# A change to a kernel

A Trainium2 kernel in raw Bass. Each change is traced through the code before it is run; then its result is given, and at the end why.

## The inputs

From the reference program:

~~~python
kernel_name = 'mk_xattn_seq_d1_seqx_r2_03d48e'
~~~

The reference program's inputs, by name, type and shape:

~~~text
x: float32 [4, 1024, 1024]
ctx_2048: float32 [4, 1601, 1024]
mask_Bx1xSxS2_ff0: float32 [4, 1, 1024, 1601]
L0_xattn_Wq: float32 [1024, 1024]
L0_xattn_bq: float32 [1024]
L0_xattn_Wk: float32 [1024, 256]
L0_xattn_bk: float32 [256]
L0_xattn_Wv: float32 [1024, 256]
L0_xattn_bv: float32 [256]
L0_xattn_Wo: float32 [1024, 1024]
L0_xattn_bo: float32 [1024]
L0_xattn_gamma: float32 [1024]
L0_xattn_beta: float32 [1024]
~~~

## The kernel

This version passes the check below. Parts that the changes do not touch are left out, as marked.

~~~python
from contextlib import ExitStack
import numpy as np
import concourse.bass as bass
from concourse import mybir
F32 = mybir.dt.float32
F32R = mybir.dt.float32r
ALU = mybir.AluOpType
ACT = mybir.ActivationFunctionType
P = 128
B, L, H = 4, 1024, 1024
S = 1601
NH, KVH, HD = 32, 8, 32
G = NH // KVH
KV = KVH * HD
KT = H // P
SCALE = float(HD) ** -0.5
# ... lines 17 to 26 stand in the diff
ST = -(-S // P)
SLAST = S - (ST - 1) * P
STACK = 3 * HD
SHIFT = STACK + 3
OQ = 256
MT = B * L // P
FMAX = 3.0e38
FAR = 1.0e37
SPAD = 1604
HALVES = ((0, 400, 400), (800, 1202, 402))
def xattn_program(nc, x, ctx_kv, mask, wq, bq, wk, bk, wv, bv, wo, bo, gamma, beta, out):
    x_flat = x.rearrange("b l h -> (b l) h")
    ctx_flat = ctx_kv.rearrange("b s h -> (b s) h")
# ... lines 40 to 46 stand in the diff
    r_dram = nc.dram_tensor("reciprocals", [NSTEP, G, LQ], F32, kind="Internal").ap()
    with ExitStack() as whole:
        ident = whole.enter_context(nc.sbuf_tensor("ident", [P, P], F32))
        mask_sum = whole.enter_context(nc.sbuf_tensor("mask_sum", [P, MT], F32))
        project(nc, x_flat, ctx_flat, mask_flat, wq, bq, wk, bk, wv, bv, q_dram, k_dram, v_dram, ident, mask_sum)
# ... lines 52 to 57 stand in the diff
        def sem(name):
            return held.enter_context(nc.semaphore(name))
# ... lines 60 to 114 stand in the diff
        full = [sb(f"full{i}", [P, XC]) for i in range(2)]
# ... lines 116 to 125 stand in the diff
        sum_done = sem("sum_done")
        sum_read = sem("sum_read")
        part_hi = sem("part_hi")
# ... lines 129 to 339 stand in the diff
    NROW = G * LQ // P
    LEAD = 6
    LAG = 2
    POOL = (0, 1, 3, 4, 6, 7, 9, 10)
    REST = tuple(st for st in range(ST) if st not in POOL)
    RINGS = (4, 2)
    SUMS_AT = 2
    PACE = [(1, 1, 0, 1) if st == SUMS_AT or (st - LAG) % ST in REST else (1, 0, 1, 0) for st in range(ST)]
    assert sum(map(sum, PACE)) == 2 * NROW
    MIXED_AT, DENOM_AT = 2, 3
    TURN_AT = 10
    NPOOL = len(POOL) - 1
    QB = 4
    NLT = LQ // P
    NB = L // LQ
    def ring(st):
        return (POOL, RINGS[0], 0) if st in POOL else (REST, RINGS[1], RINGS[0])
    def buffer(s, st):
        tiles, size, first = ring(st)
        return first + (s * len(tiles) + tiles.index(st)) % size
    def tile_before(s, st):
        tiles, size, _ = ring(st)
        n = s * len(tiles) + tiles.index(st) - size
        return n // len(tiles), tiles[n % len(tiles)]
    with ExitStack() as held:
        def sb(name, shape, dt=F32):
            return held.enter_context(nc.sbuf_tensor(name, shape, dt))
        def sem(name):
            return held.enter_context(nc.semaphore(name))
        q_sb = [sb(f"q_sb{i}", [SHIFT, G, LQ], F32R) for i in range(QB)]
        k_sb = [sb(f"k_sb{i}", [SHIFT, SPAD], F32R) for i in range(QB)]
        v_sb = [sb(f"v_sb{i}", [P, ST, HD]) for i in range(QB)]
        mask_max = sb("mask_max", [P, NLT, SPAD])
        mask_exp = sb("mask_exp", [P, NLT, S])
# ... lines 374 to 377 left out
        parts = sb("parts", [P, 3, NROW], F32R)
# ... lines 379 to 386 left out
        score = [held.enter_context(nc.psum_tensor(f"score{i}", [P, 2, 512], F32)) for i in range(2)]
        logit = [held.enter_context(nc.psum_tensor(f"logit{i}", [P, LQ], F32)) for i in range(2)]
        mixed = held.enter_context(nc.psum_tensor("mixed", [P, LQ], F32))
# ... lines 390 to 394 left out
        mask_in = [sem(f"mask_in{i}") for i in range(NLT)]
# ... lines 396 to 406 left out
        turn_done = sem("turn_done2")
# ... lines 408 to 410 left out
        exp_done = sem("exp_done")
# ... lines 412 to 417 left out
        mixed_stored = [sem(f"mixed_stored{i}") for i in range(2)]
        denom_stored = [sem(f"denom_stored{i}") for i in range(2)]
        LOGITS0, MIX0, MAX0 = QB * ST * G, QB * ST, 2 * NROW
        block = held.enter_context(nc.Block())
        @block.sync
        def _(sp):
            sp.wait_ge(flag_done, 1)
            any_mask = sp.value_load(flag[0:1, 0:1], min_val=0, max_val=1)
            def load_step(b, lq, n):
                a, j = b * NB + lq, n % QB
                step = a * KVH + n
                sp.wait_ge(logit_done, step * (ST * G) + ST * G)
                sp.sem_inc(sync_seen, 1)
                for r, part in enumerate((0, 1, 0)):
# ... lines 432 to 438 stand in the diff
                cols = slice(n * HD, (n + 1) * HD)
                sp.dma_start(v_sb[j][:, 0:ST - 1, :], v_dram[bass.ds(b * S, (ST - 1) * P), cols].rearrange("(t p) d -> p t d", p=P)).then_inc(v_in[j], 16)
                sp.dma_start(v_sb[j][0:SLAST, ST - 1, :], v_dram[bass.ds(b * S + (ST - 1) * P, SLAST), cols]).then_inc(v_in[j], 16)
            def load_mask(a, lt):
                sp.wait_ge(max_done, a * (2 * NROW * KVH) + 2 * G * (lt + 1))
                sp.sem_inc(sync_seen, 1)
                sp.dma_start(mask_max[:, lt, 0:S], mask_flat[bass.ds(a * LQ + lt * P, P), :]).then_inc(mask_in[lt], 16)
            def mask_landed(a, lt):
                sp.wait_ge(mask_in[lt], a * 16 + 16)
                sp.sem_inc(mask_ready[lt], KVH // QUAD)
            def load_mask_exp(a):
                with sp.If(any_mask > 0):
                    sp.wait_ge(logit_done, a * (KVH * ST * G) + LOGITS0)
                    sp.sem_inc(sync_seen, 1)
                    for lt in range(NLT):
                        sp.dma_start(mask_exp[:, lt, :], mask_flat[bass.ds(a * LQ + lt * P, P), :]).then_inc(mask_exp_in, 16)
            def shift(step, j):
                sp.wait_ge(turn_copied, step + 1)
                sp.sem_inc(sync_seen, 1)
# ... lines 458 to 460 left out
            def store(step, par):
                sp.wait_ge(mixed_copied, step + 1)
                sp.sem_inc(sync_seen, 1)
                sp.dma_start(a_dram[bass.ds(step, 1)].rearrange("a p l -> (a p) l"), mixed_sb[par][:]).then_inc(mixed_stored[par], 16)
                sp.wait_ge(denom_copied, step + 1)
                sp.sem_inc(sync_seen, 1)
                sp.dma_start(d_dram[bass.ds(step, 1)].rearrange("a h l -> (a h) l"), denom_sb[par][0:P:HD, :]).then_inc(denom_stored[par], 16)
            def batch(b, first=False, last=False):
                for lq in range(NB):
                    for n in range(KVH):
                        a = b * NB + lq
                        step = a * KVH + n
# ... lines 473 to 481 left out
                        final = last and lq == NB - 1
# ... lines 483 to 510 left out
        def _(pool):
# ... lines 512 to 514 left out
            for i, k in enumerate(k_sb):
                pool.wait_ge(const_done, 2 + 2 * i)
                nc.gpsimd.memset(k[0:STACK, S:SPAD].bitcast(F32), 0.0).then_inc(const_done, 1)
                pool.wait_ge(const_done, 3 + 2 * i)
                nc.gpsimd.memset(k[STACK:SHIFT, :].bitcast(F32), 1.0).then_inc(const_done, 1)
            def add(quad, s, n):
                step, st = quad * QUAD + s, POOL[n + 1]
                pool.wait_ge(exp_done, quad * (QUAD * ST * G) + (s * ST + st + 1) * G)
                if n == 0:
                    pool.wait_ge(denom_done, step + 1)
                    first = weights[buffer(s, POOL[0])]
                else:
                    pool.wait_ge(pool_added, step * NPOOL + n)
                    first = sum_pool[s % 2]
                nc.gpsimd.tensor_tensor(sum_pool[s % 2][:], first[:], weights[buffer(s, st)][:], ALU.add).then_inc(pool_added, 1)
            pool.wait_ge(flag_done, 1)
            any_mask = pool.value_load(flag[0:1, 0:1], min_val=0, max_val=1)
            with pool.Fori(0, NLQ) as a:
                with pool.If(any_mask > 0):
                    pool.wait_ge(mask_exp_in, a * (16 * NLT) + 16 * NLT)
                    pool.sem_inc(mask_exp_seen, 1)
                    nc.gpsimd.tensor_scalar(mask_exp[:], mask_exp[:], -FAR, None, ALU.max).then_inc(mask_exp_ready, KVH // QUAD)
                for q in range(KVH // QUAD):
                    for s in range(QUAD):
                        for n in range(NPOOL):
                            add(a * (KVH // QUAD) + q, s, n)
        @block.tensor
        def _(pe):
            pe.sem_inc(logit_done, LOGITS0)
            pe.sem_inc(mix_done, MIX0)
            pe.sem_inc(denom_done, 2)
            pe.wait_ge(const_done, 2 + 2 * QB)
            pe.wait_ge(count_done, 1)
            nc.tensor.matmul(denom[0:1, 0:1], count[:], ones[:, 0:1], start=True, stop=True).then_inc(total_done, 1)
            def scores(quad, m, j):
                buf, k = m // NROW % QB, m % NROW
                lt, h = k // G, k % G
                if k == 0 and j == 0:
                    pe.wait_ge(qk_in[buf], quad * 96 + 96 * (m // (NROW * QUAD) + 1))
                if not (isinstance(quad, int) and quad * QUAD * NROW + m == 0):
                    pe.wait_ge(max_done, quad * (2 * QUAD * NROW) + (2 * m + j - 1 + MAX0))
                s0, s1, w = HALVES[j]
                for c, start in enumerate((s0, s1)):
                    last = nc.tensor.matmul(score[j][:, c, 0:w], q_sb[buf][0:STACK, h, lt * P:(lt + 1) * P], k_sb[buf][0:STACK, start:start + w], start=True, stop=True)
                last.then_inc(score_done, 1)
            def turn(quad, s):
# ... lines 561 to 567 stand in the diff
                n = (s * ST + st) * G + h
                if st == 0 and h == 0:
                    pe.wait_ge(shift_in[s], quad * 48 + 48)
                    if masked:
                        pe.wait_ge(mask_exp_ready, quad + 1)
                if not (isinstance(quad, int) and quad == 0 and n < 2):
                    pe.wait_ge(exp_done, quad * (QUAD * ST * G) + (n - 1))
                if st == TURN_AT + 1 and h == 0:
                    step = quad * QUAD + s
                    pe.wait_ge(turn_copied, NSTEP if isinstance(step, int) and step == NSTEP - 1 else step + 2)
                w = min(P, S - st * P)
                keys = slice(st * P, st * P + w)
                bank = logit[h % 2]
                if masked:
                    for lt in range(NLT):
                        nc.tensor.matmul(bank[0:w, lt * P:(lt + 1) * P], mask_exp[:, lt, keys], ident[:], start=(lt == 0), stop=False, skip_group_check=True)
                nc.tensor.matmul(bank[0:w, :], k_sb[s][:, keys], q_sb[s][:, h, :], start=not masked, stop=True, skip_group_check=masked).then_inc(logit_done, 1)
            def sum_heads(out, lhs, rhs, w, start, stop, a=0, b=LQ):
                for h in range(G):
                    last = nc.tensor.matmul(out[h * HD:(h + 1) * HD, a:b], lhs, rhs[0:w, h, a:b], start=start, stop=stop, skip_group_check=b - a < LQ)
                return last
            def mix(quad, tile, a=0, b=LQ):
                s, st = tile // ST % QUAD, tile % ST
                if a == 0:
                    if st == 0:
                        pe.wait_ge(v_in[s], quad * 32 + 32)
                        if not (isinstance(quad, int) and quad * QUAD + s == 0):
                            pe.wait_ge(mixed_copied, quad * QUAD + s)
                    pe.wait_ge(exp_done, quad * (QUAD * ST * G) + (tile + 1) * G)
                w = min(P, S - st * P)
                last = sum_heads(mixed, v_sb[s][0:w, st, :], weights[buffer(s, st)], w, st == 0 and a == 0, st == ST - 1, a, b)
                if b == LQ:
                    last.then_inc(mix_done, 1)
            def total(quad, tile):
# ... lines 602 to 604 left out
                pe.wait_ge(exp_done, quad * (QUAD * ST * G) + (tile + 1) * G)
                w = min(P, S - st * P)
                sum_heads(denom, ones[0:w, :], weights[buffer(s, st)], w, st == REST[0], False)
            def denominators(step, par):
                pe.wait_ge(pool_added, step * NPOOL + NPOOL)
                sum_heads(denom, ones[:], sum_pool[par], P, False, True).then_inc(denom_done, 1)
# ... lines 611 to 656 left out
        def _(dve):
# ... lines 658 to 662 left out
            def maxima(quad, m, j):
# ... lines 664 to 672 left out
                s0, _, w = HALVES[j]
                half, whole = half_max[:, m % 2:m % 2 + 1], row_max[m // NROW % 2][:, h, lt:lt + 1]
# ... lines 675 to 708 left out
        def _(act):
# ... lines 710 to 712 left out
            def exponents(quad, s, st, h):
                n = (s * ST + st) * G + h
                before, old = tile_before(s, st)
# ... lines 716 to 754 left out
def output(nc, x_flat, wo, bo, gamma, beta, a_dram, d_dram, r_dram, out_flat):
    NT = OQ // P
    NOB = B * L // OQ
    with ExitStack() as held:
        def sb(name, shape, dt=F32):
            return held.enter_context(nc.sbuf_tensor(name, shape, dt))
        def sem(name):
            return held.enter_context(nc.semaphore(name))
# ... lines 763 to 776 left out
        acc = [held.enter_context(nc.psum_tensor(f"acc{i}", [P, 2, 512], F32)) for i in range(NT)]
        w_in, rows_in = sem("wo_in"), sem("rows_const_in")
        w_hi_done, w_lo_done = sem("wo_hi_done"), sem("wo_lo_done")
# ... lines 780 to 793 left out
        final = sem("final")
        stored = sem("out_stored")
        free = [sem(f"total_free{i}") for i in range(NT)]
        block = held.enter_context(nc.Block())
        @block.sync
        def _(sp):
            sp.dma_start(dens[:], d_dram.rearrange("a h l -> (a h l)").rearrange("(p n) -> p n", p=P)).then_inc(dens_in, 16)
            sp.dma_start(wo_raw[:], wo.rearrange("(t p) n -> p t n", p=P)).then_inc(w_in, 16)
            for row, src in ((bo_row, bo), (gamma_row, gamma), (beta_row, beta)):
                sp.dma_start(row[:], src.partition_broadcast(P)).then_inc(rows_in, 16)
            sp.wait_ge(dens_recip, 1)
            sp.dma_start(r_dram.rearrange("a h l -> (a h l)").rearrange("(p n) -> p n", p=P), dens[:]).then_inc(dens_out, 16)
            sp.wait_ge(dens_out, 16)
            def load_block(i, j):
                sp.wait_ge(a_lo_done, i * 2 + (j + 1))
                cols = slice(j * OQ, (j + 1) * OQ)
                sp.dma_start(a_in[j][:], a_dram[bass.ds(i * KVH, KVH), :, cols].rearrange("k p l -> p k l")).then_inc(a_landed[j], 16)
                for h in range(G):
                    sp.dma_start(r_in[j][h * HD:(h + 1) * HD], r_dram[bass.ds(i * KVH, KVH), h, cols].partition_broadcast(HD)).then_inc(a_landed[j], 16)
            def load_x(i, j):
                for t in range(NT):
                    sp.wait_ge(total_done, i * (2 * NT) + (j * NT + t + 1))
                    sp.dma_start(resid[t][:], x_flat[bass.ds(i * (2 * OQ) + (j * OQ + t * P), P), :]).then_inc(x_landed[t], 16)
            for j in range(2):
                load_block(0, j)
            with sp.Fori(0, NOB // 2 - 1) as i:
                for j in range(2):
                    load_x(i, j)
                    load_block(i + 1, j)
            for j in range(2):
                load_x(NOB // 2 - 1, j)
        @block.tensor
        def _(pe):
            pe.sem_inc(proj_done, 2 * NT)
            pe.wait_ge(w_lo_done, KVH)
            with pe.Fori(0, NOB // 2) as i:
                for j in range(2):
                    pe.wait_ge(a_lo_done, i * 2 + (j + 3))
                    for t in range(NT):
                        pe.wait_ge(total_done, i * (2 * NT) + (j * NT + t + 1))
                        cols = slice(t * P, (t + 1) * P)
                        for n in range(2):
                            out_cols = slice(n * 512, (n + 1) * 512)
                            terms = [(a, w, k) for a, w in ((a_hi[j], wo_hi), (a_lo[j], wo_hi), (a_hi[j], wo_lo)) for k in range(KVH)]
                            for m, (a, w, k) in enumerate(terms):
                                last = nc.tensor.matmul(acc[t][:, n, :], a[:, k, cols], w[:, k, out_cols], start=(m == 0), stop=(m == len(terms) - 1))
                        last.then_inc(proj_done, 1)
        @block.scalar
        def _(act):
            act.wait_ge(w_in, 16)
            for k in range(KVH):
                nc.scalar.copy(wo_hi[:, k, :], wo_raw[:, k, :]).then_inc(w_hi_done, 1)
            act.wait_ge(eps_done, 1)
            def split_hi(pair, j):
                act.wait_ge(normed_done, pair * 2 + (j + 1))
                act.wait_ge(proj_done, (pair * 2 + j) * NT + NT)
                nc.scalar.copy(a_hi[j][:], a_in[j][:]).then_inc(a_hi_done, 1)
            def deviations(pair, j):
                for t in range(NT):
                    act.wait_ge(chain, ((pair * 2 + j) * NT + (t + 1)) * 3)
                    nc.scalar.activation(spread[t][:, 0:1], moments[t][:, 1:2], ACT.Sqrt, bias=eps[:]).then_inc(std_done, 1)
            split_hi(0, 0)
            with act.Fori(0, NOB // 2 - 1) as i:
                split_hi(i, 1)
                deviations(i, 0)
                split_hi(i + 1, 0)
                deviations(i, 1)
            split_hi(NOB // 2 - 1, 1)
            deviations(NOB // 2 - 1, 0)
            deviations(NOB // 2 - 1, 1)
# ... lines 864 to 875 left out
            def split_lo(i, j):
                dve.wait_ge(a_hi_done, i * 2 + (j + 1))
                nc.vector.tensor_tensor(a_lo[j][:], a_in[j][:], a_hi[j][:].bitcast(F32), ALU.subtract).then_inc(a_lo_done, 1)
# ... lines 879 to 911 left out
        def _(pool):
            nc.gpsimd.memset(eps[:], EPS).then_inc(eps_done, 1)
            for t in range(NT):
                pool.sem_inc(free[t], 1)
            pool.wait_ge(rows_in, 48)
            def add_bias(i, j, t):
                pool.wait_ge(x_landed[t], i * 32 + (j * 16 + 16))
                nc.gpsimd.tensor_tensor(resid[t][:], resid[t][:], bo_row[:], ALU.add).then_inc(resid_done, 1)
            with pool.Fori(0, NOB // 2) as i:
                for j in range(2):
                    for t in range(NT):
                        add_bias(i, j, t)
                    for t in range(NT):
                        n = i * (2 * NT) + (j * NT + t)
                        pool.wait_ge(scaled, n * 2 + 2)
                        nc.gpsimd.tensor_tensor(total[t][:], total[t][:], beta_row[:], ALU.add).then_inc(final, 1)
                        pool.wait_ge(final, n + 1)
                        pool.dma_start(out_flat[bass.ds(i * (2 * OQ) + (j * OQ + t * P), P), :], total[t][:]).then_inc(stored, 16)
                        pool.wait_ge(stored, n * 16 + 16)
                        pool.sem_inc(free[t], 1)
# ... lines 932 to 945 left out
~~~

## The check

Each version is built for the chip and then run in the instruction-level simulator with its race detector on. The run must end, and the outputs must be finite and agree with the reference within bounds. A version can fail by a data race, a semaphore race, a deadlock, NaN or inf, wrong values, a read of memory that it has not written, or a refusal by the build. The simulator fills memory that was never written with NaN and refuses most reads of bytes that still belong to an earlier tile.

## Change 1, to the kernel above

~~~diff
--- before.py
+++ after.py
@@ -17,10 +17,7 @@
 EPS = 1e-6
 XC = 512
 NXC = B * L // XC
-CC = 402
-CSTART = (0, 400, 800, S - CC)
-NCC = len(CSTART)
-VSUB = (0, 128, 256, CC - P)
+NCC = -(-B * S // XC)
 LQ = 512
 NLQ = B * L // LQ
 NSTEP = NLQ * KVH
@@ -40,7 +37,7 @@
     mask_flat = mask.rearrange("b o l s -> (b o l) s")
     out_flat = out.rearrange("b l h -> (b l) h")
     q_dram = nc.dram_tensor("q_parts", [NLQ, KVH, 2, P, LQ], F32, kind="Internal").ap()
-    k_dram = nc.dram_tensor("k_parts", [B, 2, KV, S], F32, kind="Internal").ap()
+    k_dram = nc.dram_tensor("k_parts", [2, KV, B * S], F32, kind="Internal").ap()
     v_dram = nc.dram_tensor("v_rows", [B * S, KV], F32, kind="Internal").ap()
     a_dram = nc.dram_tensor("weighted", [NSTEP, P, LQ], F32, kind="Internal").ap()
     d_dram = nc.dram_tensor("denominators", [NSTEP, G, LQ], F32, kind="Internal").ap()
@@ -52,6 +49,34 @@
         attend(nc, mask_flat, q_dram, k_dram, v_dram, a_dram, d_dram, ident, mask_sum)
         output(nc, x_flat, wo, bo, gamma, beta, a_dram, d_dram, r_dram, out_flat)
 def project(nc, x_flat, ctx_flat, mask_flat, wq, bq, wk, bk, wv, bv, q_dram, k_dram, v_dram, ident, mask_sum):
+    XG, KG = KT, KV // P
+    CG = KG + XC // P
+    BESIDE = {"x": [(t,) for t in range(KT)], "ctx": [(0, 1), (2, 3), (4,), (5,), (6,), (7,)]}
+    HALF = H // 2
+    MPC = MT // NXC
+    def chunk(kind, c):
+        return c if kind == "ctx" else c + NCC
+    def sums(kind, c):
+        return c * CG if kind == "ctx" else c * XG + NCC * CG
+    def parts(kind, c):
+        return c * KG if kind == "ctx" else c * XG + NCC * KG
+    def start(c):
+        return B * S - XC if isinstance(c, int) and c == NCC - 1 else c * XC
+    def bank(kind, par, g):
+        return ((par * CG if kind == "ctx" else NCC * CG) + g) % 4
+    def final(kind, c):
+        return kind == "x" and isinstance(c, int) and c == NXC - 1
+    def all_chunks(engine, step):
+        with engine.Fori(0, NCC // 2 - 1) as i:
+            for par in range(2):
+                step("ctx", i * 2 + par, par)
+        for c in range(NCC - 3, NCC):
+            step("ctx", c, c % 2)
+        with engine.Fori(0, NXC // 2 - 1) as i:
+            for par in range(2):
+                step("x", i * 2 + par, (par + NCC) % 2)
+        for c in range(NXC - 2, NXC):
+            step("x", c, (c + NCC) % 2)
     with ExitStack() as held:
         def sb(name, shape, dt=F32):
             return held.enter_context(nc.sbuf_tensor(name, shape, dt))
@@ -60,55 +85,9 @@
         wq_hi, wq_lo = sb("wq_hi", [P, KT, H], F32R), sb("wq_lo", [P, KT, H], F32R)
         wk_hi, wk_lo = sb("wk_hi", [P, KT, KV], F32R), sb("wk_lo", [P, KT, KV], F32R)
         wv_hi, wv_lo = sb("wv_hi", [P, KT, KV], F32R), sb("wv_lo", [P, KT, KV], F32R)
-        bq_col, bk_col = sb("bq_col", [P, KT]), sb("bk_col", [P, KV // P])
+        bq_col, bk_col = sb("bq_col", [P, KT]), sb("bk_col", [P, KG])
         bq_scaled = sb("bq_scaled", [P, KT])
         bv_row = sb("bv_row", [P, KV])
-        with ExitStack() as staging:
-            w_raw = staging.enter_context(nc.sbuf_tensor("w_raw", [P, KT, H], F32))
-            kv_raw = staging.enter_context(nc.sbuf_tensor("kv_raw", [P, 2, KT, KV], F32))
-            wq_in, wk_in, wv_in, bias_in = (staging.enter_context(nc.semaphore(n)) for n in ("wq_in", "wk_in", "wv_in", "bias_in"))
-            w_hi_done, w_lo_done = (staging.enter_context(nc.semaphore(n)) for n in ("w_hi_done", "w_lo_done"))
-            ident_zero, ident_done = (staging.enter_context(nc.semaphore(n)) for n in ("ident_zero", "ident_done"))
-            parts = (
-                (wq_in, w_raw[:], wq_hi, wq_lo),
-                (wk_in, kv_raw[:, 0], wk_hi, wk_lo),
-                (wv_in, kv_raw[:, 1], wv_hi, wv_lo),
-            )
-            block = staging.enter_context(nc.Block())
-            @block.sync
-            def _(sp):
-                sp.dma_start(w_raw[:], wq.rearrange("(t p) n -> p t n", p=P)).then_inc(wq_in, 16)
-                sp.dma_start(kv_raw[:, 0], wk.rearrange("(t p) n -> p t n", p=P)).then_inc(wk_in, 16)
-                sp.dma_start(kv_raw[:, 1], wv.rearrange("(t p) n -> p t n", p=P)).then_inc(wv_in, 16)
-                with nc.allow_non_contiguous_dma(reason="biases by column"):
-                    sp.dma_start(bq_col[:], bq.rearrange("(c p) -> p c", p=P)).then_inc(bias_in, 16)
-                    sp.dma_start(bk_col[:], bk.rearrange("(c p) -> p c", p=P)).then_inc(bias_in, 16)
-                sp.dma_start(bv_row[:], bv.partition_broadcast(P)).then_inc(bias_in, 16)
-            @block.scalar
-            def _(act):
-                for raw_in, raw, hi, _ in parts:
-                    act.wait_ge(raw_in, 16)
-                    for t in range(KT):
-                        nc.scalar.copy(hi[:, t, :], raw[:, t, :]).then_inc(w_hi_done, 1)
-            @block.vector
-            def _(dve):
-                n = 0
-                for _, raw, hi, lo in parts:
-                    for t in range(KT):
-                        n += 1
-                        dve.wait_ge(w_hi_done, n)
-                        nc.vector.tensor_tensor(lo[:, t, :], raw[:, t, :], hi[:, t, :].bitcast(F32), ALU.subtract).then_inc(w_lo_done, 1)
-                dve.wait_ge(bias_in, 48)
-                nc.vector.tensor_scalar(bq_scaled[:], bq_col[:], SCALE, None, ALU.mult).then_inc(w_lo_done, 1)
-                dve.wait_ge(w_lo_done, 3 * KT + 1)
-            @block.gpsimd
-            def _(pool):
-                nc.gpsimd.memset(ident[:], 0.0).then_inc(ident_zero, 1)
-                pool.wait_ge(ident_zero, 1)
-                nc.gpsimd.affine_select(out=ident[:], in_=ident[:], compare_op=ALU.not_equal, fill=1.0, base=0,
-                                        pattern=[[-1, P]], channel_multiplier=1).then_inc(ident_done, 1)
-                pool.wait_ge(ident_done, 1)
-        MPC = MT // (B * NCC)
         rows = sb("rows", [P, XC // P, H])
         t_hi = [sb(f"t_hi{i}", [P, KT, XC], F32R) for i in range(2)]
         t_lo = [sb(f"t_lo{i}", [P, KT, XC], F32R) for i in range(2)]
@@ -116,10 +95,21 @@
         o_hi = [sb(f"o_hi{i}", [P, XC], F32R) for i in range(2)]
         o_lo = [sb(f"o_lo{i}", [P, XC], F32R) for i in range(2)]
         v_out = [sb(f"v_out{i}", [P, KV]) for i in range(2)]
-        mask_tile = [sb(f"mask_tile{i}", [P, S]) for i in range(MPC)]
+        landing = sb("landing", [P, 2 * S])
+        LAND = 2 * S // H
         turned = [held.enter_context(nc.psum_tensor(f"turned{i}", [P, XC], F32)) for i in range(2)]
         summed = [held.enter_context(nc.psum_tensor(f"summed{i}", [P, XC], F32)) for i in range(4)]
-        rows_in = sem("rows_in")
+        w_pieces = [(w.rearrange("(t p) n -> p t n", p=P)[:, t:t + n], hi[:, t:t + n, :], lo[:, t:t + n, :])
+                    for w, hi, lo, n in ((wk, wk_hi, wk_lo, H // KV), (wv, wv_hi, wv_lo, H // KV), (wq, wq_hi, wq_lo, 1))
+                    for t in range(0, KT, n)]
+        KVW = 2 * KT * KV // H
+        W_RUNS = (range(KVW), range(KVW, KVW + 3), range(KVW + 3, KVW + 6), range(KVW + 6, len(w_pieces)))
+        w_in = [sem(f"w_in{i}") for i in range(LAND)]
+        w_hi_done, w_lo_done = sem("w_hi_done"), sem("w_lo_done")
+        bias_in = sem("bias_in")
+        bias_done = sem("bias_done")
+        ident_zero, ident_done = sem("ident_zero"), sem("ident_done")
+        rows_in = [sem(f"rows_in{i}") for i in range(2)]
         turn_done = sem("turn_done")
         hi_done = sem("hi_done")
         lo_done = sem("lo_done")
@@ -129,211 +119,214 @@
         part_lo = sem("part_lo")
         part_stored = sem("part_stored")
         v_stored = sem("v_stored")
-        mask_in = sem("mask_tile_in")
+        mask_in = [sem(f"mask_tile_in{i}") for i in range(2)]
         mask_summed = sem("mask_summed")
         mask_seen = sem("mask_seen")
         part_free = [sem(f"part_free{i}") for i in range(2)]
         v_free = [sem(f"v_free{i}") for i in range(2)]
-        XG, CG = KT, KV // P + len(VSUB)
-        NX_SLICE, NX_SUM, NX_PART = NXC * KT, NXC * XG, NXC * XG // 2
-        def slices(kind, c):
-            return c * KT if kind == "x" else c * KT + NX_SLICE
-        def sums(kind, c):
-            return c * XG if kind == "x" else c * CG + NX_SUM
-        def landed(kind, c):
-            return c * 16 + 16 if kind == "x" else c * 32 + (16 * NXC + 32)
-        def width(kind):
-            return XC if kind == "x" else CC
         block = held.enter_context(nc.Block())
         @block.sync
         def _(sp):
-            def load_x(c):
-                sp.dma_start(rows[:], x_flat[bass.ds(c * XC, XC), :].rearrange("(t p) h -> p t h", p=P)).then_inc(rows_in, 16)
-            load_x(0)
-            with sp.Fori(1, NXC) as c:
-                sp.wait_ge(turn_done, c * KT)
-                load_x(c)
-            with sp.Fori(0, B) as b:
-                for n, start in enumerate(CSTART):
-                    sp.wait_ge(turn_done, b * (NCC * KT) + (NX_SLICE + n * KT))
-                    sp.dma_start(rows[:, 0:3, :], ctx_flat[bass.ds(b * S + start, 3 * P), :].rearrange("(t p) h -> p t h", p=P)).then_inc(rows_in, 16)
-                    sp.dma_start(rows[0:CC - 3 * P, 3, :], ctx_flat[bass.ds(b * S + (start + 3 * P), CC - 3 * P), :]).then_inc(rows_in, 16)
+            def load(kind, c, half):
+                u = chunk(kind, c)
+                if not (isinstance(u, int) and u == 0):
+                    sp.wait_ge(turn_done, u * KT + (half - 1) * KT // 2)
+                src, first = (ctx_flat, start(c)) if kind == "ctx" else (x_flat, c * XC)
+                cols = slice(half * HALF, (half + 1) * HALF)
+                sp.dma_start(rows[:, :, cols], src[bass.ds(first, XC), cols].rearrange("(t p) h -> p t h", p=P)).then_inc(rows_in[half], 16)
+            def load_mask(c, j):
+                tile = c * MPC + j
+                sp.wait_ge(mask_summed, tile + 1)
+                sp.dma_start(landing[:, j % 2 * S:(j % 2 + 1) * S], mask_flat[bass.ds(tile * P, P), :]).then_inc(mask_in[j % 2], 16)
+            def step(kind, c, par):
+                following = ("x", 0) if isinstance(c, int) and (kind, c) == ("ctx", NCC - 1) else (kind, c + 1)
+                for half in range(2):
+                    if kind == "x":
+                        for j in ((0, 1, 2), (3,))[half]:
+                            load_mask(c, j)
+                    if not final(kind, c):
+                        load(*following, half)
+            for half in range(2):
+                load("ctx", 0, half)
+            with nc.allow_non_contiguous_dma(reason="biases by column"):
+                sp.dma_start(bq_col[:], bq.rearrange("(c p) -> p c", p=P)).then_inc(bias_in, 16)
+                sp.dma_start(bk_col[:], bk.rearrange("(c p) -> p c", p=P)).then_inc(bias_in, 16)
+            sp.dma_start(bv_row[:], bv.partition_broadcast(P)).then_inc(bias_in, 16)
+            all_chunks(sp, step)
         @block.tensor
         def _(pe):
-            pe.sem_inc(sum_done, 2 * XG)
-            def turn(kind, c):
-                n0 = slices(kind, c)
-                pe.wait_ge(rows_in, landed(kind, c))
-                for t in range(KT):
-                    pe.wait_ge(lo_done, n0 + (t + 1))
-                    for at in range(0, width(kind), P):
-                        w = min(P, width(kind) - at)
-                        last = nc.tensor.transpose(turned[t % 2][:, at:at + w], rows[0:w, at // P, t * P:(t + 1) * P], ident[0:w, 0:w])
-                    last.then_inc(turn_done, 1)
+            pe.sem_inc(sum_done, 1)
+            pe.wait_ge(ident_done, 1)
+            def turn(u, t):
+                if t % (KT // 2) == 0:
+                    pe.wait_ge(rows_in[t // (KT // 2)], u * 16 + 16)
+                pe.wait_ge(lo_done, u * KT + (t + 1))
+                for a in range(XC // P):
+                    last = nc.tensor.transpose(turned[t % 2][:, a * P:(a + 1) * P], rows[:, a, t * P:(t + 1) * P], ident[:])
+                last.then_inc(turn_done, 1)
             def three(acc, pairs):
-                n = 0
-                for lhs, rhs in pairs:
+                for n, (lhs, rhs) in enumerate(pairs):
                     last = nc.tensor.matmul(acc, lhs, rhs, start=(n == 0), stop=(n == len(pairs) - 1))
-                    n += 1
                 last.then_inc(sum_done, 1)
-            def multiply(kind, c, par):
-                n0, g = sums(kind, c), 0
-                off = 0 if kind == "x" else par * CG
-                pe.wait_ge(lo_done, slices(kind, c) + (KT + 2))
+            def step(kind, c, par):
+                u = chunk(kind, c)
                 hi, lo = t_hi[par], t_lo[par]
-                w_hi, w_lo, tiles = (wq_hi, wq_lo, KT) if kind == "x" else (wk_hi, wk_lo, KV // P)
-                for ct in range(tiles):
-                    pe.wait_ge(sum_read, n0 + (g + 1))
-                    cols = slice(ct * P, (ct + 1) * P)
-                    three(summed[(off + g) % 4][:, 0:width(kind)],
-                          [(w[:, t, cols], m[:, t, 0:width(kind)]) for w, m in ((w_hi, hi), (w_hi, lo), (w_lo, hi)) for t in range(KT)])
-                    g += 1
-                if kind == "ctx":
-                    for v0 in VSUB:
-                        pe.wait_ge(sum_read, n0 + (g + 1))
-                        three(summed[(off + g) % 4][:, 0:KV],
-                              [(m[:, t, v0:v0 + P], w[:, t, :]) for m, w in ((hi, wv_hi), (lo, wv_hi), (hi, wv_lo)) for t in range(KT)])
-                        g += 1
-            turn("x", 0)
+                for g, beside in enumerate(BESIDE[kind]):
+                    if not final(kind, c):
+                        for t in beside:
+                            turn(u + 1, t)
+                    if g == 0:
+                        pe.wait_ge(lo_done, u * KT + (KT + 2))
+                    pe.wait_ge(sum_read, sums(kind, c) + (g + 1))
+                    acc = summed[bank(kind, par, g)]
+                    if kind == "x" or g < KG:
+                        w_hi, w_lo = (wq_hi, wq_lo) if kind == "x" else (wk_hi, wk_lo)
+                        cols = slice(g * P, (g + 1) * P)
+                        three(acc[:], [(w[:, t, cols], m[:, t, :]) for w, m in ((w_hi, hi), (w_hi, lo), (w_lo, hi)) for t in range(KT)])
+                    else:
+                        cols = slice((g - KG) * P, (g - KG + 1) * P)
+                        three(acc[:, 0:KV], [(m[:, t, cols], w[:, t, :]) for m, w in ((hi, wv_hi), (lo, wv_hi), (hi, wv_lo)) for t in range(KT)])
+            for t in range(KT):
+                turn(0, t)
+            pe.wait_ge(w_lo_done, KVW)
+            with pe.Fori(0, NCC // 2 - 1) as i:
+                for par in range(2):
+                    step("ctx", i * 2 + par, par)
+            for c in range(NCC - 3, NCC):
+                step("ctx", c, c % 2)
+            pe.wait_ge(w_lo_done, KVW + KT)
             with pe.Fori(0, NXC // 2 - 1) as i:
                 for par in range(2):
-                    turn("x", i * 2 + (par + 1))
-                    multiply("x", i * 2 + par, par)
-            turn("x", NXC - 1)
-            multiply("x", NXC - 2, 0)
-            turn("ctx", 0)
-            multiply("x", NXC - 1, 1)
-            with pe.Fori(0, B * NCC // 2 - 1) as i:
-                for par in range(2):
-                    turn("ctx", i * 2 + (par + 1))
-                    multiply("ctx", i * 2 + par, par)
-            turn("ctx", B * NCC - 1)
-            multiply("ctx", B * NCC - 2, 0)
-            multiply("ctx", B * NCC - 1, 1)
+                    step("x", i * 2 + par, (par + NCC) % 2)
+            for c in range(NXC - 2, NXC):
+                step("x", c, (c + NCC) % 2)
         @block.scalar
         def _(act):
-            def split_hi(kind, c, par):
-                n0 = slices(kind, c)
-                before = c * XG + XG if kind == "x" else (c + 9) * XG if isinstance(c, int) and c < 2 else c * CG + (NX_SUM + 2 * XG - CG)
-                act.wait_ge(sum_done, before)
-                for t in range(KT):
-                    act.wait_ge(turn_done, n0 + (t + 1))
-                    nc.scalar.copy(t_hi[par][:, t, 0:width(kind)], turned[t % 2][:, 0:width(kind)]).then_inc(hi_done, 1)
-            def parts_hi(kind, c, par):
-                n0 = sums(kind, c) + 2 * XG
-                off = 0 if kind == "x" else par * CG
-                if kind == "ctx":
-                    if not (isinstance(c, int) and c == 0):
-                        act.wait_ge(mask_summed, c * MPC)
-                    for j in range(MPC):
-                        act.dma_start(mask_tile[j][:], mask_flat[bass.ds(c * (MPC * P) + j * P, P), :]).then_inc(mask_in, 16)
-                for g in range(KT if kind == "x" else KV // P):
-                    act.wait_ge(sum_done, n0 + (g + 1))
-                    seq = c * (XG // 2) + g // 2 if kind == "x" else c + NX_PART
-                    act.wait_ge(part_free[g % 2], seq + 1)
-                    acc = summed[(off + g) % 4][:, 0:width(kind)]
-                    if kind == "x":
-                        ins = nc.scalar.activation(o_hi[g % 2][:, 0:XC], acc, ACT.Identity, bias=bq_scaled[:, g:g + 1], scale=SCALE)
-                    else:
-                        ins = nc.scalar.activation(o_hi[g % 2][:, 0:CC], acc, ACT.Identity, bias=bk_col[:, g:g + 1])
-                    ins.then_inc(part_hi, 1)
-            split_hi("x", 0, 0)
-            with act.Fori(0, NXC // 2 - 1) as i:
-                for par in range(2):
-                    split_hi("x", i * 2 + (par + 1), 1 - par)
-                    parts_hi("x", i * 2 + par, par)
-            split_hi("x", NXC - 1, 1)
-            parts_hi("x", NXC - 2, 0)
-            split_hi("ctx", 0, 0)
-            parts_hi("x", NXC - 1, 1)
-            split_hi("ctx", 1, 1)
-            parts_hi("ctx", 0, 0)
-            with act.Fori(0, B * NCC // 2 - 1) as i:
-                split_hi("ctx", i * 2 + 2, 0)
-                parts_hi("ctx", i * 2 + 1, 1)
-                split_hi("ctx", i * 2 + 3, 1)
-                parts_hi("ctx", i * 2 + 2, 0)
-            parts_hi("ctx", B * NCC - 1, 1)
+            def landed(n):
+                hi = w_pieces[n][1]
+                return landing[:, n % LAND * H:(n % LAND + 1) * H].rearrange("p (t n) -> p t n", t=hi.shape[1])
+            def load_weights(pieces):
+                for n in pieces:
+                    if n >= LAND:
+                        act.wait_ge(w_lo_done, n - LAND + 1)
+                    act.dma_start(landed(n), w_pieces[n][0]).then_inc(w_in[n % LAND], 16)
+            def split_weights_hi(pieces):
+                for n in pieces:
+                    act.wait_ge(w_in[n % LAND], n // LAND * 16 + 16)
+                    nc.scalar.copy(w_pieces[n][1], landed(n)).then_inc(w_hi_done, 1)
+            load_weights(range(LAND))
+            def split_hi(u, t, par):
+                act.wait_ge(turn_done, u * KT + (t + 1))
+                nc.scalar.copy(t_hi[par][:, t, :], turned[t % 2][:]).then_inc(hi_done, 1)
+            def step(kind, c, par):
+                u, n0 = chunk(kind, c), sums(kind, c)
+                act.wait_ge(sum_done, n0 + 1)
+                for g, beside in enumerate(BESIDE[kind]):
+                    if not final(kind, c):
+                        for t in beside:
+                            split_hi(u + 1, t, 1 - par)
+                    if kind == "ctx" and isinstance(c, int) and g == 2:
+                        split_weights_hi(W_RUNS[c - NCC + 4])
+                    if kind == "x" or g < KG:
+                        act.wait_ge(sum_done, n0 + (g + 2))
+                        act.wait_ge(part_free[g % 2], c + 1 if kind == "ctx" else c * (XG // 2) + (NCC + g // 2 + 1))
+                        acc = summed[bank(kind, par, g)][:]
+                        if kind == "x":
+                            ins = nc.scalar.activation(o_hi[g % 2][:], acc, ACT.Identity, bias=bq_scaled[:, g:g + 1], scale=SCALE)
+                        else:
+                            ins = nc.scalar.activation(o_hi[g % 2][:], acc, ACT.Identity, bias=bk_col[:, g:g + 1])
+                        ins.then_inc(part_hi, 1)
+                if kind == "ctx" and isinstance(c, int) and c < NCC - 1:
+                    load_weights(W_RUNS[c - NCC + 5])
+            for t in range(KT):
+                split_hi(0, t, 0)
+            split_weights_hi(range(KVW - LAND))
+            load_weights(range(LAND, KVW))
+            split_weights_hi(range(KVW - LAND, KVW))
+            load_weights(W_RUNS[1])
+            act.wait_ge(bias_in, 48)
+            act.wait_ge(bias_done, 1)
+            all_chunks(act, step)
         @block.vector
         def _(dve):
             dve.sem_inc(lo_done, 2)
             dve.sem_inc(sum_read, 4)
-            def split_lo(kind, c, par):
-                n0 = slices(kind, c)
-                for t in range(KT):
-                    dve.wait_ge(hi_done, n0 + (t + 1))
-                    w = width(kind)
-                    nc.vector.tensor_tensor(t_lo[par][:, t, 0:w], turned[t % 2][:, 0:w], t_hi[par][:, t, 0:w].bitcast(F32), ALU.subtract).then_inc(lo_done, 1)
-            def parts_lo(kind, c, par):
-                n0 = sums(kind, c)
-                p0 = c * XG if kind == "x" else c * (KV // P) + NXC * XG
-                off = 0 if kind == "x" else par * CG
-                w, tiles = (XC, KT) if kind == "x" else (CC, KV // P)
-                for g in range(tiles):
-                    dve.wait_ge(part_hi, p0 + (g + 1))
-                    acc = summed[(off + g) % 4][:, 0:w]
-                    if kind == "x":
-                        ins = nc.vector.tensor_scalar(full[g % 2][:, 0:w], acc, SCALE, bq_scaled[:, g:g + 1], ALU.mult, ALU.add)
+            dve.sem_inc(mask_summed, 2)
+            def split_lo(u, t, par):
+                dve.wait_ge(hi_done, u * KT + (t + 1))
+                nc.vector.tensor_tensor(t_lo[par][:, t, :], turned[t % 2][:], t_hi[par][:, t, :].bitcast(F32), ALU.subtract).then_inc(lo_done, 1)
+            def split_weights_lo(pieces):
+                for n in pieces:
+                    _, hi, lo = w_pieces[n]
+                    dve.wait_ge(w_hi_done, n + 1)
+                    raw = landing[:, n % LAND * H:(n % LAND + 1) * H].rearrange("p (t n) -> p t n", t=hi.shape[1])
+                    nc.vector.tensor_tensor(lo, raw, hi.bitcast(F32), ALU.subtract).then_inc(w_lo_done, 1)
+            def sum_mask(c, j):
+                dve.wait_ge(mask_in[j % 2], c * (8 * MPC) + (j // 2 + 1) * 16)
+                dve.sem_inc(mask_seen, 1)
+                nc.vector.tensor_reduce(mask_sum[:, bass.ds(c * MPC + j, 1)], landing[:, j % 2 * S:(j % 2 + 1) * S], mybir.AxisListType.X, ALU.add,
+                                        apply_absolute_value=True).then_inc(mask_summed, 1)
+            def step(kind, c, par):
+                u, n0 = chunk(kind, c), sums(kind, c)
+                for g, beside in enumerate(BESIDE[kind]):
+                    if not final(kind, c):
+                        for t in beside:
+                            split_lo(u + 1, t, 1 - par)
+                    if kind == "ctx" and isinstance(c, int) and g == 2:
+                        split_weights_lo(W_RUNS[c - NCC + 4])
+                    acc = summed[bank(kind, par, g)]
+                    if kind == "x" or g < KG:
+                        dve.wait_ge(part_hi, parts(kind, c) + (g + 1))
+                        if kind == "x":
+                            ins = nc.vector.tensor_scalar(full[g % 2][:], acc[:], SCALE, bq_scaled[:, g:g + 1], ALU.mult, ALU.add)
+                        else:
+                            ins = nc.vector.tensor_scalar(full[g % 2][:], acc[:], bk_col[:, g:g + 1], None, ALU.add)
+                        ins.then_inc(sum_read, 1)
+                        dve.wait_ge(sum_read, n0 + (g + 5))
+                        nc.vector.tensor_tensor(o_lo[g % 2][:], full[g % 2][:], o_hi[g % 2][:].bitcast(F32), ALU.subtract).then_inc(part_lo, 1)
                     else:
-                        ins = nc.vector.tensor_scalar(full[g % 2][:, 0:w], acc, bk_col[:, g:g + 1], None, ALU.add)
-                    ins.then_inc(sum_read, 1)
-                    dve.wait_ge(sum_read, n0 + (g + 5))
-                    nc.vector.tensor_tensor(o_lo[g % 2][:, 0:w], full[g % 2][:, 0:w], o_hi[g % 2][:, 0:w].bitcast(F32), ALU.subtract).then_inc(part_lo, 1)
-                if kind == "ctx":
-                    for j in range(len(VSUB)):
-                        g = tiles + j
-                        dve.wait_ge(sum_done, n0 + (g + 1 + 2 * XG))
-                        dve.wait_ge(v_free[j % 2], c * 2 + (j // 2 + 1))
-                        nc.vector.tensor_tensor(v_out[j % 2][:], summed[(off + g) % 4][:, 0:KV], bv_row[:], ALU.add).then_inc(sum_read, 1)
-                    dve.wait_ge(mask_in, c * (16 * MPC) + 16 * MPC)
-                    dve.sem_inc(mask_seen, MPC)
-                    for j in range(MPC):
-                        nc.vector.tensor_reduce(mask_sum[:, bass.ds(c * MPC + j, 1)], mask_tile[j][:], mybir.AxisListType.X, ALU.add, apply_absolute_value=True).then_inc(mask_summed, 1)
-            split_lo("x", 0, 0)
-            with dve.Fori(0, NXC // 2 - 1) as i:
-                for par in range(2):
-                    split_lo("x", i * 2 + (par + 1), 1 - par)
-                    parts_lo("x", i * 2 + par, par)
-            split_lo("x", NXC - 1, 1)
-            parts_lo("x", NXC - 2, 0)
-            split_lo("ctx", 0, 0)
-            parts_lo("x", NXC - 1, 1)
-            with dve.Fori(0, B * NCC // 2 - 1) as i:
-                for par in range(2):
-                    split_lo("ctx", i * 2 + (par + 1), 1 - par)
-                    parts_lo("ctx", i * 2 + par, par)
-            split_lo("ctx", B * NCC - 1, 1)
-            parts_lo("ctx", B * NCC - 2, 0)
-            parts_lo("ctx", B * NCC - 1, 1)
-            dve.wait_ge(mask_summed, MT)
+                        j = g - KG
+                        dve.wait_ge(sum_done, n0 + (g + 2))
+                        dve.wait_ge(v_free[j % 2], c * (XC // P // 2) + (j // 2 + 1))
+                        nc.vector.tensor_tensor(v_out[j % 2][:], acc[:, 0:KV], bv_row[:], ALU.add).then_inc(sum_read, 1)
+                    if kind == "x" and g % 2:
+                        sum_mask(c, g // 2)
+            for t in range(KT):
+                split_lo(0, t, 0)
+            split_weights_lo(W_RUNS[0])
+            dve.wait_ge(bias_in, 48)
+            nc.vector.tensor_scalar(bq_scaled[:], bq_col[:], SCALE, None, ALU.mult).then_inc(bias_done, 1)
+            dve.wait_ge(bias_done, 1)
+            all_chunks(dve, step)
+            dve.wait_ge(mask_summed, 2 + MT)
         @block.gpsimd
         def _(pool):
+            nc.gpsimd.memset(ident[:], 0.0).then_inc(ident_zero, 1)
+            pool.wait_ge(ident_zero, 1)
+            nc.gpsimd.affine_select(out=ident[:], in_=ident[:], compare_op=ALU.not_equal, fill=1.0, base=0,
+                                    pattern=[[-1, P]], channel_multiplier=1).then_inc(ident_done, 1)
             for i in range(2):
                 pool.sem_inc(part_free[i], 1)
                 pool.sem_inc(v_free[i], 1)
-            with pool.Fori(0, NXC) as c:
-                for g in range(KT):
-                    pool.wait_ge(part_lo, c * XG + (g + 1))
+            def step(kind, c, par):
+                p0 = parts(kind, c)
+                for g in range(XG if kind == "x" else KG):
+                    pool.wait_ge(part_lo, p0 + (g + 1))
                     for n, part in enumerate((o_hi, o_lo)):
-                        dst = q_dram[bass.ds(c, 1), g, n].rearrange("a p l -> (a p) l")
+                        if kind == "x":
+                            dst = q_dram[bass.ds(c, 1), g, n].rearrange("a p l -> (a p) l")
+                        else:
+                            dst = k_dram[n, g * P:(g + 1) * P, bass.ds(start(c), XC)]
                         pool.dma_start(dst, part[g % 2][:].bitcast(F32)).then_inc(part_stored, 16)
-                    pool.wait_ge(part_stored, c * (32 * XG) + 32 * (g + 1))
+                    pool.wait_ge(part_stored, p0 * 32 + 32 * (g + 1))
                     pool.sem_inc(part_free[g % 2], 1)
-            with pool.Fori(0, B) as b:
-                for n, start in enumerate(CSTART):
-                    for g in range(KV // P):
-                        seq = NXC * XG + n * (KV // P) + g + 1
-                        pool.wait_ge(part_lo, b * (NCC * KV // P) + seq)
-                        for m, part in enumerate((o_hi, o_lo)):
-                            dst = k_dram[bass.ds(b, 1), m, g * P:(g + 1) * P, start:start + CC].rearrange("b p s -> (b p) s")
-                            pool.dma_start(dst, part[g % 2][:, 0:CC].bitcast(F32)).then_inc(part_stored, 16)
-                        pool.wait_ge(part_stored, b * (32 * NCC * KV // P) + 32 * seq)
-                        pool.sem_inc(part_free[g % 2], 1)
-                    for j, v0 in enumerate(VSUB):
-                        pool.wait_ge(sum_read, b * (NCC * CG) + (NX_SUM + n * CG + KV // P + j + 1 + 4))
-                        pool.dma_start(v_dram[bass.ds(b * S + (start + v0), P), :], v_out[j % 2][:]).then_inc(v_stored, 16)
-                        pool.wait_ge(v_stored, b * (16 * NCC * len(VSUB)) + 16 * (n * len(VSUB) + j + 1))
+                if kind == "ctx":
+                    for j in range(XC // P):
+                        pool.wait_ge(sum_read, sums(kind, c) + (KG + j + 1 + 4))
+                        pool.dma_start(v_dram[bass.ds(start(c) + j * P, P), :], v_out[j % 2][:]).then_inc(v_stored, 16)
+                        pool.wait_ge(v_stored, c * (16 * XC // P) + 16 * (j + 1))
                         pool.sem_inc(v_free[j % 2], 1)
+            all_chunks(pool, step)
 def attend(nc, mask_flat, q_dram, k_dram, v_dram, a_dram, d_dram, ident, mask_sum):
     QUAD = 4
     NQUAD = NSTEP // QUAD
@@ -432,7 +425,7 @@
                     src = q_dram[bass.ds(a, 1), n, part].rearrange("a (h d) l -> (a d) h l", d=HD)
                     sp.dma_start(q_sb[j][r * HD:(r + 1) * HD].bitcast(F32), src).then_inc(qk_in[j], 16)
                 for r, part in enumerate((0, 0, 1)):
-                    src = k_dram[bass.ds(b, 1), part, n * HD:(n + 1) * HD, :].rearrange("b d s -> (b d) s")
+                    src = k_dram[part, n * HD:(n + 1) * HD, bass.ds(b * S, S)]
                     sp.dma_start(k_sb[j][r * HD:(r + 1) * HD, 0:S].bitcast(F32), src).then_inc(qk_in[j], 16)
                 sp.wait_ge(mix_done, step * ST + ST)
                 sp.sem_inc(sync_seen, 1)
@@ -561,7 +554,7 @@
                 step = quad * QUAD + s
                 pe.wait_ge(rest_done, step * 4 + 4)
                 if not (isinstance(step, int) and step == 0):
-                    pe.wait_ge(exp_done, quad * (QUAD * ST * G) + ((s - 1) * ST + TURN_AT + 1) * G)
+                    pe.wait_ge(exp_done, quad * (QUAD * ST * G) + (((s - 1) * ST + TURN_AT) * G + 3))
                 pe.sem_inc(parts_seen, 1)
                 nc.tensor.transpose(logit[0][0:3 * NROW, 0:P], parts[:].bitcast(F32).rearrange("p a r -> p (a r)"), ident[:]).then_inc(turn_done, 1)
             def logits(quad, s, st, h, masked):
~~~

### Trace

1. Hunks in order.
- Constants: `CC`, `CSTART` and `VSUB` go. `NCC = -(-6404 // 512)` = 13.
- `k_dram` becomes `[2, KV, B*S]`.
- `project` gains helpers: KG=2, CG=6, XG=8, MPC=4, and the order becomes ctx first, then x.
- The staging block (w_raw, kv_raw, its own Block) goes. Weights now pass through `landing` `[P, 3202]` inside the main block. `mask_tile` goes, and masks also land in `landing`.
- Semaphores become `w_in[3]`, `rows_in[2]`, `mask_in[2]`, `bias_done` and others.
- All five engine streams of `project` are rewritten.
- `attend`: the k load source is flat, and `turn` waits for a lower `exp_done`.

2. Space. Weights take 65536 + 32768 = 98304 bytes. Biases 1096 give 99400; `rows` 16384 gives 115784; t_hi/t_lo 65536 give 181320; full/o_hi/o_lo 12288 give 193608; v_out 2048 gives 195656; landing 12808 gives 208464; ident and mask_sum 640 give 209104. The Trainium skill's SBUF page gives about 208 KiB usable. The old version had two mask tiles of 6404 bytes, the same 12808, beside the same resident buffers. It fits, with about 3,700 bytes left.

3. Chunk coverage. `all_chunks` runs ctx c = 0..9 in `Fori(0, 5)`, then 10, 11, 12; x c = 0..5 in `Fori(0, 3)`, then 6, 7. The last ctx start is 5892, overlapping chunk 11 (5632..6143). Do the two DRAM writes collide? Pool waits `part_stored` to `p0 * 32 + 32 * (g + 1)` and `v_stored` after each store, so chunk 12's writes follow the landed ones and carry the same rows.

4. Rows. Chunk u, half h, waits `turn_done >= u*8 + (h-1)*4`. For u=1 this is 4 and 8: turns 0..3 read columns 0..511, turns 4..7 the rest. For x chunk 0, u=13, the thresholds are 100 and 104. PE waits `rows_in[half] >= u*16+16` per half, one DMA per half per chunk, and the next DMA comes only after turns that passed that wait. The counts close.

5. Turned and t buffers. `turn` waits `lo_done >= u*8+t+1` with 2 preset, so split_lo two turns earlier has finished. ACT waits `sum_done >= n0+1` before refilling `t_hi[1-par]`; with 1 preset, this means every product of chunk c-1 is done. The DVE write follows `hi_done`. Ordered.

6. Banks. ctx par 0 uses 0,1,2,3,0,1; par 1 uses 2,3,0,1,2,3; chunk 12 ends on bank 1, and x starts at 78 % 4 = 2. With `sum_read` preset to 4, the wait n0+g+1 means the sum four back has been read. For a K or Q sum ACT's read precedes DVE's through `part_hi`. No gap.

7. Deadlock question. In step c all three engines take `beside` in the same order: turns, hi and lo copies, then product g. PE needs `w_lo_done >= 4` before ctx 0 and 12 before x. ACT and DVE reach pieces 0..3 before `all_chunks`, pieces 4..6 at c=10, 7..9 at c=11, 10..11 at c=12, always at g==2. PE's earlier turns and sums do not read the wq pieces. Progress holds.

8. Weight pieces. There are 2+2+8 = 12, LAND = 3202 // 1024 = 3. Piece n sits at columns (n%3)*1024. ACT loads n after `w_lo_done >= n-2`, so the previous occupant has been split. `w_in[n%3]` thresholds are 16, 32, 48, 64, with the prior one already consumed by ACT. Among weights alone, `landing` is safe.

9. Masks against weights in `landing`. Who else writes it, and behind what? `sp.dma_start(landing[:, j % 2 * S:(j % 2 + 1) * S], ...)` follows only `sp.wait_ge(mask_summed, tile + 1)`. For tiles 0 and 1 this asks 1 and 2, and `dve.sem_inc(mask_summed, 2)` at the start of the DVE stream already meets both. What holds SP back is its program order: the step for ctx 12 issues x chunk 0's loads after `turn_done >= 104`, and the step for x 0 goes directly to `load_mask(0, 0)` and `load_mask(0, 1)`.

10. When is turn_done 104? Initial turns give 8, and the step for ctx c turns chunk c+1, so the step for ctx 11 completes chunk 12's turns: 13*8 = 104. That is before PE's product g=5 of chunk 11. At this moment ACT is at `split_hi(12, 7)` in its step 11. Only after it does ACT reach `load_weights(W_RUNS[3])`, pieces 10 and 11, which wait `w_lo_done >= 8` and `>= 9` only. They land at columns 1024..2047 (slot 1) and 2048..3071 (slot 2), and are split at g==2 of step 12, after `split_hi(13, 0..4)`, which itself needs the x rows just requested.

11. Overlap: mask tile 0 fills columns 0..1600, tile 1 fills 1601..3201. Piece 10 meets both tiles, piece 11 meets tile 1. Could another edge close this? SP has no wait on `w_in`, `w_hi_done` or `w_lo_done`. ACT has none on `mask_in`. Both merely follow turn 104, which orders neither before the other. The DMA page says transfers from SP and ACT interleave on the same 16 engines, and a dependent transfer must wait for the completion semaphore. Nothing orders the two writes, nor the mask writes against ACT's copy and DVE's subtract of pieces 10 and 11.

12. Earlier piece 9 (slot 0): turn(12, 7) needs `lo_done` 104 with 2 preset, hence split_lo (12, 5) at g=3, after DVE's split of 7..9 at g=2. Those reads come first in DVE's queue, which the TensorE and PSUM pages call strict FIFO. The exposed pieces are 10 and 11, the wq rows for t = 6 and 7.

13. Remaining places. `mask_in[j%2]` thresholds c*32 + 16 or 32 match two DMAs per semaphore per chunk, each issued after the sum two back. In `attend`, the flat k slice b*S..b*S+S matches the new layout. The new `turn` wait counts h = 0, 1, 2 of tile TURN_AT; the transpose writes `logit[0]`, whose last user there is h=2. The call's place in the PE stream is left out.

14. Weighing. The build and the ctx phase show no fault. The first fault met is at the ctx-to-x handover: SP's mask loads and ACT's loads of pieces 10 and 11 share bytes of `landing` with no order between them, on every schedule. Wrong wq values would also follow if a mask lands before the split, but the race detector should meet the unordered accesses first. The forecast is a data race in `landing`.

Verdict before the run: it fails with a data race (chance of passing: 4 in 100).

### Result

The version failed with a data race.

~~~text
RaceCondition: Single-core race (core 0)
WRITE(landing) without proper synchronization with prior op WRITE(landing) that updates w_in1 to 64, but this WRITE only waited on w_in1 >= 48. Both are SDMA packets (numbered per (queue, engine) ring, over the whole run, in the order their producers registered them): prior is packets on HWDGE queue of Activation (qActDynamicHW) engines 0,1,2,3,4,5,6,7,8,9,10,11,12,13,14,15 (#10 on engine 0); current is packets on HWDGE queue of SP (qSPDynamicHW) engines 0,1,2,3,4,5,6,7,8,9,10,11,12,13,14,15 (#31 on engine 0): different DMA queues, and nothing but a waited semaphore orders packets across queue [cut]
Prior Instruction I-2627 : ACT DMACopy wait:S[w_lo_done]>=8 out=[dt.float32@landing_set+1024:[[3202, 128], [1, 1024]]] in=[dt.float32@in_L0_xattn_Wq_set+786432:[[1024, 128], [1, 1024]]] queue=qActDynamicHW mode=Copy oob_is_err=True cce_op=AluOpType.bypass single_packet=False ant_dge_precooked=True  update:S[w_in1]+=16
Current Instruction I-136 :  SP DMACopy out=[dt.float32@landing_set:[[3202, 128], [1, 1601]], R64[SP_bcreg0_lo:SP_bcreg0_hi]] in=[dt.float32@in_mask_Bx1xSxS2_ff0_set:R[SP_tmp_134][[1601, 128], [1, 1601]], R64[SP_bcreg0_lo:SP_bcreg0_hi]] queue=qSPDynamicHW mode=Copy oob_is_err=True cce_op=AluOpType.bypass single_packet=False ant_dge_precooked=True  update:S[mask_tile_in0]+=16
~~~

## Trying a fix

Steps 9 to 11 found it: `w_in1` reaching 64 is piece 10's load, and mask tile 0 waited only on 48. SP needs `w_lo_done` at 12 before `load_mask`. Step 7 missed a cycle: mask 2 precedes x chunk 1's rows, yet needs `sum_mask(0, 0)` behind their `split_lo`.

~~~diff
--- before.py
+++ after.py
@@ -143,8 +143,10 @@
                 for half in range(2):
                     if kind == "x":
-                        for j in ((0, 1, 2), (3,))[half]:
+                        for j in ((0, 1), (2, 3))[half]:
                             load_mask(c, j)
                     if not final(kind, c):
                         load(*following, half)
+                if isinstance(c, int) and (kind, c) == ("ctx", NCC - 1):
+                    sp.wait_ge(w_lo_done, len(w_pieces))
             for half in range(2):
                 load("ctx", 0, half)
~~~

At 12, DVE has read every weight piece, and each read follows ACT's copy and the landed load. SP waits after requesting x chunk 0, all that those splits need. With masks 0 and 1 before half 0, turns 0 to 3 lead to both sums, which release masks 2 and 3, then half 1 for turn 4. No buffer or count changes. The left-out attention lines remain the main risk. Chance of passing: 85 in 100.

The patched version passed the check.

The run confirms that both hunks together end with no race and right values, though not on a chip. It tests neither hunk alone: the first failure stopped at the race, so the cycle rests on the printed code. The wait cures the race. It also orders a little more than `landing` needs: of the two exposed pieces mask tile 0 meets only piece 10, for which a count of 11 would do, and x chunk 1's row load for half 0, which touches only `rows`, now also follows the last weight split. The same wait inside `load_mask` would serve too, with the same order, since masks 0 and 1 stand before that row load (not run). The 48 in the message reaches SP through `turn_done`; SP itself waits on no `w_in`.

## Why change 1 failed

The rule comes from the message and the DMA page: only waited semaphores order DMAs of two queues, here in a chain that starts at the first DMA's completion. Here the chain is `w_in`, `w_hi_done`, `w_lo_done`. A chip could therefore mix mask and weight bytes in `wq_hi` and `wq_lo` (not run). The earlier kernel staged the weights in `w_raw` and `kv_raw` inside a Block of their own, which ended before `mask_tile` was allocated.

The second rule, from the code: a queue must not wait for work that needs a load queued behind that wait. The earlier kernel loaded masks from ACT, so SP's row loads never stood behind one.

The trace in hindsight. The forecast of a data race in `landing` was right. Steps 9 to 11 decided it: the preset `mask_summed`, the common event turn 104, and the columns of pieces 10 and 11. Piece 11 against tile 1 follows from the code and was not reported. The result settles the doubt in step 11 over a hidden edge between SP and ACT.

The conclusion of step 7, "Progress holds", is false by the code. It left out SP's mask loads, and with the old grouping the third one closes a cycle at x chunk 0; the race ended the run before that could show. Step 13 checked the `mask_in` thresholds but not that `load_mask`'s wait on `mask_summed` stands before the row loads in SP's queue.

The patched version's pass supports step 6 on banks and step 2 on space, in the build and the simulator only. Step 13 leaves the position of the `turn` call in the PE stream on left-out lines; the patched version has the same wait there.

To carry over. When separate staging buffers are merged into one, check that each load of the second user waits for the first user's last read of the bytes that it overwrites, and discount any semaphore preset that lets the first trips through. Then check that no load stands behind a wait for work that needs that load.
